# A change to a kernel

A Trainium2 kernel in raw Bass. Each change is traced through the code before it is run; then its result is given, and at the end why.

## The inputs

From the reference program:

~~~python
kernel_name = 'mk_xattn_ffn_d4_seqx_r8_77b4ba'
~~~

The reference program's inputs, by name, type and shape:

~~~text
x: float32 [16, 64, 512]
ctx_4096: float32 [16, 64, 512]
mask_1x1xSxS2_ff0: float32 [1, 1, 64, 64]
L0_xattn_Wq: float32 [64, 64]
L0_xattn_bq: float32 [64]
L0_xattn_Wk: float32 [64, 64]
L0_xattn_bk: float32 [64]
L0_xattn_Wv: float32 [64, 64]
L0_xattn_bv: float32 [64]
L0_xattn_Wo: float32 [64, 64]
L0_xattn_bo: float32 [64]
L0_ffn_A: float32 [8, 16, 512]
L0_ffn_B: float32 [8, 512, 16]
L0_ffn_Wr: float32 [8, 512]
L0_ffn_br: float32 [8]
L1_xattn_Wq: float32 [1536, 512]
L1_xattn_Wk: float32 [384, 512]
L1_xattn_Wv: float32 [384, 512]
L1_xattn_Wo: float32 [512, 1536]
L1_ffn_A: float32 [4, 16, 512]
L1_ffn_B: float32 [4, 512, 16]
L1_ffn_Wr: float32 [4, 512]
L2_xattn_q_proj_w: float32 [4096, 512]
L2_xattn_k_proj_w: float32 [1024, 512]
L2_xattn_v_proj_w: float32 [1024, 512]
L2_xattn_o_proj_w: float32 [512, 4096]
L2_xattn_q_norm_w: float32 [128]
L2_xattn_k_norm_w: float32 [128]
L2_ffn_W_base: float32 [512, 512]
L2_ffn_b_base: float32 [512]
L2_ffn_W_router: float32 [8, 512]
L2_ffn_b_router: float32 [8]
L2_ffn_lora_A: float32 [8, 512, 16]
L2_ffn_lora_B: float32 [8, 16, 512]
L3_xattn_Wq: float32 [512, 4096]
L3_xattn_Wk: float32 [512, 1024]
L3_xattn_Wv: float32 [512, 1024]
L3_xattn_Wo: float32 [4096, 512]
L3_xattn_q_norm_w: float32 [128]
L3_xattn_k_norm_w: float32 [128]
L3_ffn_weight_packed: int32 [4096, 32]
L3_ffn_weight_scales: float32 [4096]
L3_ffn_weight_zeros: float32 [4096]
L3_ffn_bias: float32 [512]
~~~

## The kernel

This version passes the check below. Parts that the changes do not touch are left out, as marked.

~~~python
from contextlib import ExitStack
import numpy as np
import concourse.bass as bass
from concourse import mybir
ALU = mybir.AluOpType
ACT = mybir.ActivationFunctionType
AX = mybir.AxisListType
F32 = mybir.dt.float32
F32R = mybir.dt.float32r
I32 = mybir.dt.int32
P = 128
D = 512
KD = D // P
B, S = 16, 64
T = B * S // P
HG = 4
NB = 2
W0 = 16
H0 = 8
PAD0 = W0 // 2
KW = D + W0
# ... lines 22 to 44 left out
def build(nc, a):
# ... lines 46 to 48 left out
    F0 = Experts(8, 16, False, 2, 0)
# ... lines 50 to 54 left out
    steps0 = [(p, w) for p in range(2) for w in range(W0)]
    direct = lambda p, w: w >= W0 - 2 or (p == 0 and w < 2)
# ... lines 57 to 69 left out
    with ExitStack() as ctx:
        used = nc.sbuf_usable_end - nc.sbuf_bytes_remaining
        def at(name, shape, dt, offset):
            n = int(np.prod(shape[1:])) * 4
            return nc.alloc_sbuf_tensor_at(name, shape, dt, offset=offset), offset + (n + 31) // 32 * 32
# ... lines 75 to 79 left out
        w_at = o
# ... lines 81 to 109 left out
        xn = [None, None]
        for s in range(2):
            xn[s], o = at(f"xn{s}", [P, D], F32, o)
        bias, o = at("bias_rows", [P, D], F32, o)
        bias_at = o
        o += 256
        work = o
        qkh = [None, None]; vh = [None] * 4; vl = [None] * 4
        sq, o = at("squares", [P, QC], F32, work)
# ... lines 119 to 123 left out
        qT, o = at("qT", [P, HG * P], F32, o)
        kT, o = at("kT", [P, 2 * P], F32, o)
# ... lines 126 to 136 left out
        assert o <= nc.sbuf_usable_end, o - nc.sbuf_usable_end
        lr, o = at("low_logits", [P, T, 136], F32, work)
        gated, o = at("gated", [P, T, P], F32, o)
        gT, o = at("gatedT", [P, T, P], F32, o)
        Bf, o = at("expert_out", [P, D], F32, o)
        z, o = at("z", [P, T, 8], F32, o)
        z2, o = at("z2", [P, T, 8], F32, o)
        z3, o = at("z3", [P, T, 8], F32, o)
        zr, o = at("zr", [P, T], F32, o)
        zs, o = at("zs", [P, T], F32, o)
        zt, o = at("zt", [P, T], F32, o)
        pair, o = at("pairs", [P, T, 8, 8], F32, o)
        pair2, o = at("pairs2", [P, T, 4, 4], F32, o)
        gates, o = at("gates", [P, T, 8], F32, o)
        assert o <= nc.sbuf_usable_end
        packed, o = at("packed", [P, 4, 256], I32, wo_at)
        low4, o = at("low4", [P, 4, 256], I32, o)
        wdq, o = at("w_dequant", [P, 4, 8, 32, 2], F32, o)
        assert o <= w_end
        wsc, o = at("w_scales", [P, 4, 8], F32, bias_at)
        wze, o = at("w_zeros", [P, 4, 8], F32, o)
# ... lines 158 to 163 stand in the diff
        v0_at = o
        V0, o = at("v_padded", [P, T, KW], F32, o)
        o_l0, _ = at("o_l0", [P, T, D], F32, o)
        K0, o = at("k_padded", [P, T, KW], F32, o)
        E0, o = at("head_sum", [P, 2, 32], F32, o)
        w0, o = at("w_l0", [P, 4, P], F32, o)
        b0, o = at("b_l0", [P, 4], F32, o)
# ... lines 171 to 189 stand in the diff
            ps[name] = ctx.enter_context(nc.psum_tensor("ps_" + name, [P, 512], F32))
        sems = {}
        def sem(name):
            if name not in sems:
                sems[name] = ctx.enter_context(nc.semaphore(name))
            return sems[name]
        STEP = {
            "pe": ["kv_mm", "q_mm", "qkT_mm", "s_mm", "pT_mm", "av_mm", "y_mm"],
            "act": ["v_hi", "qT_ev", "exp", "pT_hi", "oT_hi", "squared"],
            "dve": ["v_lo", "hat", "hat_k", "kT_ev", "smax", "ssub", "ssum", "srec", "prob", "pT_lo", "oT_lo", "x_add", "sumsq", "meansq"],
            "pool": ["rnorm"],
        }
        block = ctx.enter_context(nc.Block())
        def prime(eng, who):
            for name in STEP[who]:
                eng.sem_inc(sem(name), START)
        def tile_of(H, k, t, s):
            return H[:, k, 2 * t:2 * t + 2, :, s].rearrange("p b j -> p (b j)")
        def row(t3, i):
            return t3[:, bass.ds(i, 1), :].rearrange("p a b -> p (a b)")
        def bh_rows(t):
            r = 32 * (t % 4) + 16 * (t // 4)
            return slice(r, r + 16)
        e_bank = lambda j: ps[("s", "pT", "oT")[j % 3]]
        out_bank = lambda t: ps[("s", "pT", "oT", "y")[t % 4]]
        def lr_bank(t, cols):
            return ps["kT"][:, 256 * t:256 * t + cols] if t < 2 else ps[("s", "pT")[t % 2]][:, 0:cols]
        def dense_bank(t):
            return ps["qT"] if t == 0 else ps[("y", "oT", "kT")[(t - 1) % 3]]
        def norm_bank(phase, t):
            if phase % 2:
                return ps[("q", "kv")[t % 2]]
            return ps[("s", "pT", "qT", "kT", "s", "pT", "s", "pT")[t]]
        @block.sync
        def _(sp):
            sp.dma_start(w0[:, :, :], a["w0"]).then_inc(sem("w0_in"), 16)
            sp.dma_start(b0[:, :], a["b0"]).then_inc(sem("b0_in"), 16)
            for h in range(T // 2):
                sp.dma_start(ctxn[:, 2 * h:2 * h + 2, :], a["ctx"][2 * h * P:2 * (h + 1) * P, :].rearrange("(t p) d -> p t d", p=P))\
                    .then_inc(sem(f"ctx_in{h}"), 16)
            sp.dma_start(E0[:, :, :], a["head_sum"]).then_inc(sem("e_in"), 16)
# ... lines 231 to 237 left out
            sp.dma_start(bias[:, :], a["f2_bias"].partition_broadcast(P)).then_inc(sem("small_in"), 16)
# ... lines 239 to 248 left out
            def load_group(l, g, name):
                for c in range(KD):
                    load(c, l.c0 + g * CHUNKS + c, a[name + "_qkv"][bass.ds(g, 1), c].rearrange("o p n -> (o p) n"))
                for c in range(2):
                    load(c, l.c0 + g * CHUNKS + KD + c,
                         a[name + "_o"][bass.ds(g, 1), :, c * STG:c * STG + l.o_cols(c)].rearrange("o p n -> (o p) n"))
            for c in range(2):
                load(c, F0.c0 + c, a["f0_ar"][c])
            sp.wait_ge(sem("pads"), 2)
            for t in range(T):
                sp.wait_ge(sem("v_ev"), t + 1)
                for k in range(4):
                    sp.dma_start(Vb[bh_rows(t), 2 * k:2 * k + 2, :], V0[32 * k:32 * k + 32, t, :]).then_inc(sem("vb_in"), 16)
            for c in range(2, KD):
                load(c, F0.c0 + c, a["f0_ar"][c])
# ... lines 264 to 273 left out
            for g in range(0, L1.groups):
                load_group(L1, g, "l1")
            load_experts(F1, a["f1_ar"])
            sp.wait_ge(sem("x_add"), L1.end)
            sp.dma_start(Bf[0:F1.er, :], a["f1_b"]).then_inc(sem("ff_in"), 16)
            for g in range(0, L2.groups):
                load_group(L2, g, "l2")
            load_experts(F2, a["f2_ar"])
            sp.wait_ge(sem("x_add"), L2.end)
            sp.dma_start(Bf[:, :], a["f2_b"]).then_inc(sem("ff_in"), 16)
            for g in range(0, L3.groups):
                load_group(L3, g, "l3")
            sp.wait_ge(sem("bias_add"), T)
            sp.dma_start(bias[:, :], a["f3_bias"].partition_broadcast(P)).then_inc(sem("bias_in"), 16)
            sp.wait_ge(sem("y_mm"), L3.end - T)
            sp.dma_start(packed[:, :, :], a["packed"].rearrange("(t p) c -> p t c", p=P)).then_inc(sem("pk_in"), 16)
            for t in range(T):
                sp.wait_ge(sem("dense_add"), T + t + 1)
                sp.dma_start(a["out"][t * P:(t + 1) * P, :], X[:, t, :]).then_inc(sem("out"), 16)
            sp.wait_ge(sem("out"), 16 * T)
# ... lines 294 to 300 stand in the diff
                    pe.matmul(out, sh, mh, start=(k == 0), stop=False)
                    pe.matmul(out, sh, ml, start=False, stop=False)
                    last = pe.matmul(out, sl, mh, start=False, stop=(k == n - 1))
                return last
            def norm_T(phase, t):
                pe.wait_ge(sem("ln_xn"), phase * T + t + 1)
                last_user = t - 2 if phase % 2 or t >= 6 else t - 4
                if last_user >= 0:
                    pe.wait_ge(sem("ln_lo"), (phase - 1) * T + last_user + 1)
                bank = norm_bank(phase, t)
                for k in range(KD):
                    last = pe.transpose(bank[:, k * P:(k + 1) * P], xn[t % 2][:, k * P:(k + 1) * P], ident[:, :])
# ... lines 313 to 349 stand in the diff
                    if direct(p, w):
                        pe.wait_ge(sem("pv"), j + 1)
                    else:
                        pe.wait_ge(sem("pair"), pair_no[j] + 1)
                    for d in range(4):
                        if j == W0:
                            pe.wait_ge(sem("acc_ev"), d + 1)
                        pe.matmul(ps_acc[:, d, :], ident[:, :], prod_of[j % RING][:, d, :], start=(w == 0),
                                  stop=(w == W0 - 1), skip_group_check=True).then_inc(sem("acc_mm"), 1)
                def weight_sum(w):
                    pe.wait_ge(sem("e_exp"), w + 1)
                    pe.matmul(ps["y"][:, :], ident[:, :], dots[:, w, :], start=(w == 0), stop=(w == W0 - 1),
                              skip_group_check=True).then_inc(sem("e_sum"), 1)
                def out(t):
                    pe.wait_ge(sem(f"o_in{t}"), 64)
                    if t >= 4:
                        pe.wait_ge(sem("x_l0"), t - 3)
                    pe.matmul(out_bank(t)[:, :], w0[:, 3, :], o_l0[:, t, :], start=True, stop=True).then_inc(sem("y_l0"), 1)
                pe.wait_ge(sem("small_in"), SMALL)
                pe.wait_ge(sem("e_cast"), 1)
                for j in added:
                    if j == W0:
                        for w in range(W0 // 2, W0):
                            weight_sum(w)
                    add_products(j)
                    if j < W0 and added.index(j) < W0 // 2:
# ... lines 376 to 381 left out
            def dequantised_T(k):
                pe.wait_ge(sem("wdq"), 2)
                bank = ps[("qT", "kT", "s", "pT")[k]]
                wk = wdq[:, :, :, :, :].rearrange("p t g j e -> p t (g j e)")
                for o_ in range(4):
                    last = pe.transpose(bank[:, o_ * P:(o_ + 1) * P], wk[:, o_, k * P:(k + 1) * P], ident[:, :])
                last.then_inc(sem("wdq_T"), 1)
            def experts(f, phase, index, x_done, part=None):
# ... lines 390 to 395 left out
                products = lambda t, c: [(tile_of(HTh, k, t, 1), tile_of(HTl, k, t, 1), wh[:, k, c], wl[:, k, c])
                                         for k in range(KD)]
                def low_rank(t):
                    if cols:
# ... lines 400 to 402 left out
                        passes(lr_bank(t, cols), products(t, slice(off, off + cols)))\
                            .then_inc(sem("lr_mm"), 1)
                def dense(t):
                    if off:
# ... lines 407 to 409 left out
                        elif t == 1:
                            pe.wait_ge(sem("x_add"), x_done)
                        elif t == 3 and f is not None:
                            pe.wait_ge(sem("lr_ev"), index * T + 2)
                        passes(dense_bank(t)[:, :], products(t, slice(0, D))).then_inc(sem("dense_mm"), 1)
                def gates_T(h):
                    pe.wait_ge(sem("gated"), 2 * index + h + 1)
                    for j in range(4):
                        last = pe.transpose(ps[("qT", "kT")[h]][0:f.er, j * P:j * P + P],
                                            gated[:, 4 * h + j, 0:f.er], ident[:, :])
                    last.then_inc(sem("gT_mm"), 1)
                def expand(t):
# ... lines 422 to 424 left out
                    pe.matmul(ps[("oT", "y", "q", "kv")[t % 4]][:, :], gT[0:f.er, t, :], Bf[0:f.er, :],
# ... lines 426 to 437 left out
                elif index == 0:
# ... lines 439 to 471 left out
            def attention(l, phase, fill):
                d, cols = l.d, l.cols
                def project(n, t, slot, g):
# ... lines 475 to 479 left out
                    for j in range(l.tiles):
# ... lines 481 to 484 left out
                        last = passes(ps["kv"][:, j * 2 * d:(j + 1) * 2 * d],
                                      [(st_(HTh, k), st_(HTl, k), WQh[slot][:, k, HG * d:cols],
                                        WQl[slot][:, k, HG * d:cols]) for k in range(KD)])
                    last.then_inc(sem("kv_mm"), 1)
# ... lines 489 to 493 left out
                def transpose_qk(n):
# ... lines 495 to 498 left out
                    for h in range(HG):
                        pe.transpose(ps["qT"][0:d, h * P:(h + 1) * P], hat[:, h * d:(h + 1) * d], ident[:, :])
                    for j in range(l.tiles):
                        last = pe.transpose(ps["kT"][0:d, j * P:(j + 1) * P],
                                            hat[:, (HG + j) * d:(HG + j + 1) * d], ident[:, :])
                    last.then_inc(sem("qkT_mm"), 1)
                def scores(n):
# ... lines 506 to 508 left out
                    for hp in range(2):
                        for b in range(NB):
                            c = (hp * NB + b) * l.keys
                            last = pe.matmul(ps["s"][:, c:c + l.keys], qT[0:d, (b * 2 + hp) * P:(b * 2 + hp + 1) * P],
                                             kT[0:d, b * l.keys:(b + 1) * l.keys], start=True, stop=True)
                    last.then_inc(sem("s_mm"), 1)
                def transpose_p(n):
                    pe.wait_ge(sem("prob"), n + 1)
                    pe.wait_ge(sem("pT_lo"), n)
                    if l.tiles == 2:
                        for b in range(NB):
                            for hp in range(2):
                                c = (hp * NB + b) * P
                                last = pe.transpose(ps["pT"][:, (b * 2 + hp) * P:(b * 2 + hp + 1) * P],
                                                    sc[:, c:c + P], ident[:, :])
                    else:
                        for hp in range(2):
                            last = pe.transpose(ps["pT"][:, hp * P:(hp + 1) * P], sc[:, hp * P:(hp + 1) * P],
                                                ident[:, :])
                    last.then_inc(sem("pT_mm"), 1)
                def values(n, v):
# ... lines 530 to 532 left out
                    if l.tiles == 2:
                        for b in range(NB):
                            c = slice(b * 2 * P, (b + 1) * 2 * P)
                            last = passes(ps["oT"][0:d, c], [(vh[v][:, b * d:(b + 1) * d], vl[v][:, b * d:(b + 1) * d],
                                                              pTh[:, c], pTl[:, c])])
                    else:
                        last = passes(ps["oT"][0:d, :], [(vh[v][:, 0:d], vl[v][:, 0:d], pTh[:, :], pTl[:, :])])
                    last.then_inc(sem("av_mm"), 1)
# ... lines 541 to 566 left out
                for i in range(0, l.groups // 2):
                    for s in range(2 * T):
# ... lines 569 to 582 left out
                        if s < 2 * T - 2:
                            full_step()
                            continue
# ... lines 586 to 610 left out
            experts(F0, 1, 0, 0)
# ... lines 612 to 620 left out
        def _(act):
            prime(act, "act")
            act.sem_inc(sem("dots_ev"), 2)
# ... lines 624 to 634 left out
            def cut_experts(f, only=None):
                n = f.cols + (D if f.dense else 0)
                for c in range(KD) if only is None else (only,):
                    cut_hi(c, f.c0 + c, WQh[f.slot][:, c, 0:n], P, n)
            def cut_chunk(l, c, slot, g=None):
                k = l.c0 + c + (0 if g is None else g * CHUNKS)
                if c < KD:
                    cut_hi(c, k, WQh[slot][:, c, 0:l.cols], P, l.cols)
                else:
                    n = l.o_cols(c - KD)
                    cut_hi(c, k, WOh[slot][:, 2 * (c - KD):2 * (c - KD) + n // D, :].rearrange("p h n -> p (h n)"),
                           P, n)
            def norm_x(phase, t):
                act.wait_ge(sem("ln_shift"), 2 * phase + t // 4 + 1)
                if t >= 2:
                    act.wait_ge(sem("ln_T"), (phase - 1) * T + t - 1)
                act.activation(xn[t % 2][:, :], X[:, t, :], ACT.Identity, bias=shift[:, t:t + 1],
                               scale=rstd[:, t:t + 1]).then_inc(sem("ln_xn"), 1)
            def norm_hi(phase, t):
                act.wait_ge(sem("ln_T"), (phase - 1) * T + t + 1)
                copy(HTh[:, :, 2 * t:2 * t + 2, :, 1], norm_bank(phase, t)[:, :].rearrange("p (k b j) -> p k b j", k=KD, b=NB))\
# ... lines 656 to 672 stand in the diff
                def first_weights(w):
                    if w < 6:
                        act.wait_ge(sem("e_sub"), w // 2 + 1)
                    else:
                        act.wait_ge(sem("e_sub_pool"), w - 5)
                    if w >= 3:
                        act.wait_ge(sem("pv"), w - 2)
                    exp_of(w, e_bank(w)[:, :]).then_inc(sem("e_ps"), 1)
                    exp_of(w, dots[:, w, :]).then_inc(sem("e_exp"), 1)
                def second_weights(w):
                    act.wait_ge(sem("e_exp"), w + 1)
                    act.wait_ge(sem("pv"), W0 + w - 2)
                    copy(e_bank(W0 + w)[:, :], dots[:, w, :]).then_inc(sem("e_ps"), 1)
                def acc_out(d):
                    act.wait_ge(sem("acc_mm"), 4 * (added.index(W0) - 1) + d + 1)
                    copy(o_bh[:, d, :], ps_acc[:, d, :]).then_inc(sem("acc_ev"), 1)
                for w in range(W0):
                    dots_out(w)
                    if w == 2:
                        act.wait_ge(sem("small_in"), SMALL)
                        copy(ident_r[:, :], ident[:, :]).then_inc(sem("e_cast"), 1)
                    if 4 <= w < 4 + KD:
                        cut_experts(F0, w - 4)
                for w in range(W0):
                    first_weights(w)
                for w in range(W0):
# ... lines 699 to 705 left out
            def experts(f, phase, cuts):
# ... lines 707 to 715 left out
                def gates_T(h):
                    act.wait_ge(sem("gT_mm"), 2 * index + h + 1)
                    copy(gT[0:f.er, 4 * h:4 * h + 4, :].rearrange("p t n -> p (t n)"),
                         ps[("qT", "kT")[h]][0:f.er, :]).then_inc(sem("gT_ev"), 1)
# ... lines 720 to 750 left out
            def dequantised_hi(k):
                act.wait_ge(sem("wdq_T"), k + 1)
                copy(WQh[1][:, k, 0:D], ps[("qT", "kT", "s", "pT")[k]][:, :]).then_inc(sem("wdq_hi"), 1)
            def attention(l, f, phase):
                d = l.d
                def v_and_squares(n, v):
                    act.wait_ge(sem("kv_mm"), n + 1)
                    act.wait_ge(sem("av_mm"), n - 3)
                    kv = ps["kv"][:, 0:l.tiles * 2 * d].rearrange("p (j c) -> p j c", j=l.tiles)
                    if l.norm_eps is not None:
                        act.wait_ge(sem("sumsq"), n - NORM0)
                        act.activation(sq[:, HG * d:(HG + l.tiles) * d].rearrange("p (j c) -> p j c", j=l.tiles),
                                       kv[:, :, 0:d], ACT.Square)
                    copy(vh[v][:, 0:l.tiles * d].rearrange("p (j c) -> p j c", j=l.tiles), kv[:, :, d:2 * d])\
# ... lines 765 to 768 left out
                def qT_out(n):
                    act.wait_ge(sem("qkT_mm"), n + 1)
                    act.wait_ge(sem("s_mm"), n)
                    copy(qT[0:d, :].rearrange("p (b h q) -> p h b q", b=NB, h=HG),
                         ps["qT"][0:d, :].rearrange("p (h b q) -> p h b q", h=HG, b=NB)).then_inc(sem("qT_ev"), 1)
# ... lines 774 to 777 left out
                def pT_out(n):
                    act.wait_ge(sem("pT_mm"), n + 1)
                    act.wait_ge(sem("av_mm"), n)
                    if l.tiles == 2:
                        copy(pTh[:, :], ps["pT"][:, :]).then_inc(sem("pT_hi"), 1)
                    else:
                        for b in range(NB):
                            last = copy(pTh[b * S:(b + 1) * S, b * 2 * P:(b + 1) * 2 * P],
                                        block_of(b))
                        last.then_inc(sem("pT_hi"), 1)
                def block_of(b):
                    return ps["pT"][b * S:(b + 1) * S, 0:2 * P]
                by_head = lambda v: v[0:d, :].rearrange("p (h b q) -> p b h q", h=HG, b=NB)
                from_batch = lambda v: v[0:d, :].rearrange("p (b h q) -> p b h q", b=NB, h=HG)
                def oT_out(n):
                    act.wait_ge(sem("av_mm"), n + 1)
                    act.wait_ge(sem("y_mm"), n)
                    if not l.packed:
                        copy(by_head(oTh), from_batch(ps["oT"])).then_inc(sem("oT_hi"), 1)
                        return
                    copy(by_head(oTh)[:, :, 0:3], from_batch(ps["oT"])[:, :, 0:3])
                    for c in range(3):
                        last = copy(oTh[d:P, c * P:(c + 1) * P].rearrange("p (b q) -> p b q", b=NB), tail_of(c))
                    last.then_inc(sem("oT_hi"), 1)
                def tail_of(c):
                    return ps["oT"][c * 32:(c + 1) * 32, :].rearrange("p (b h q) -> p h b q", b=NB, h=HG)[:, 3]
# ... lines 804 to 815 left out
                for i in range(0, l.groups // 2):
                    for s in range(2 * T):
# ... lines 818 to 840 left out
                        if 0 <= c < CHUNKS:
# ... lines 842 to 845 left out
                            else:
# ... lines 847 to 849 left out
                                if c < KD and f is not None:
                                    if i > last_i - 1:
                                        act.wait_ge(sem("y_mm"), n - 1)
                                        cut_experts(f, c)
# ... lines 854 to 885 left out
            experts(F0, 1, cuts)
# ... lines 887 to 900 left out
        def _(pool):
# ... lines 902 to 912 left out
            def cut_experts(f, chunks=range(KD)):
                n = f.cols + (D if f.dense else 0)
                for c in chunks:
                    cut_lo(c, f.c0 + c, WQl[f.slot][:, c, 0:n], WQh[f.slot][:, c, 0:n], P, n)
# ... lines 917 to 925 left out
            def norm_rstd(phase, h):
                tt = slice(4 * h, 4 * h + 4)
                pool.wait_ge(sem("ln_mv"), phase * T + 4 * h + 4)
                if phase:
                    pool.wait_ge(sem("ln_xn"), (phase - 1) * T + 4 * h + 4)
                pool.tensor_scalar(ve[:, tt], mv[:, tt, 1], LNEPS, None, ALU.add).then_inc(sem("ln_ve"), 1)
                pool.tensor_scalar(mneg[:, tt], mv[:, tt, 0], -1.0, None, ALU.mult).then_inc(sem("ln_ve"), 1)
                pool.wait_ge(sem("ln_ve"), 4 * phase + 2 * h + 2)
                pool.tensor_tensor(rstd[:, tt], ve[:, tt], mhalf[:, 0:4], ALU.pow).then_inc(sem("ln_rstd"), 1)
                pool.wait_ge(sem("ln_rstd"), 2 * phase + h + 1)
                pool.tensor_tensor(shift[:, tt], mneg[:, tt], rstd[:, tt], ALU.mult).then_inc(sem("ln_shift"), 1)
            def attention(l, f, phase):
# ... lines 938 to 948 left out
                for i in range(0, l.groups // 2):
                    for s in range(2 * T):
# ... lines 951 to 956 left out
                                norms(n + 2)
                        c = s % T - 1
                        if 0 <= c < CHUNKS:
                            slot = slots[(s // T + 1) % 2]
                            if s < T:
                                cut_chunk(l, c, slot, i * 2 + 1)
                            else:
                                if i < last_i:
                                    cut_chunk(l, c, slot, i * 2 + 2)
                                if c < KD and f is not None:
                                    if i > last_i - 1:
                                        cut_experts(f, (c,))
                        if s == 2 * T - 4:
                            if i > last_i - 1:
                                norm_rstd(phase + 1, 0)
                norm_rstd(phase + 1, 1)
            def add_bias(phase, tiles):
                for t in tiles:
                    pool.wait_ge(sem("ln_xn"), phase * T + t + 1)
# ... lines 976 to 982 stand in the diff
            def pair_sum(j):
                pool.wait_ge(sem("pv"), j + 2)
                even, odd = prod_of[j % RING], prod_of[j % RING + 1]
                pool.tensor_tensor(even[:, :, :], even[:, :, :], odd[:, :, :], ALU.add).then_inc(sem("pair"), 1)
            def over_sum(k):
                pool.wait_ge(sem("acc_ev"), 2 * k + 2)
                pool.wait_ge(sem("rec"), 1)
                oo = o_bh[:, 2 * k:2 * k + 2, :]
                pool.tensor_tensor(oo, oo, rec[:, :].unsqueeze(1).to_broadcast([P, 2, D]), ALU.mult).then_inc(sem("o_first"), 1)
            for j in pair_no:
                if j == W0 + 10:
                    over_sum(0)
                    over_sum(1)
                pair_sum(j)
            norm_rstd(1, 0)
            norm_rstd(1, 1)
            def cut_ctx(c):
                pool.wait_ge(sem("ctx_hi"), c + 1)
                sub(HTl[:, c, :, :, 0], ctxT[:, c, :].rearrange("p (b j) -> p b j", b=B),
# ... lines 1002 to 1031 left out
        def _(dve):
# ... lines 1033 to 1050 left out
            def windowed_attention():
                for pad in (K0, V0):
                    dve.memset(pad[:, :, 0:PAD0], 0.0)
                    dve.memset(pad[:, :, PAD0 + D:KW], 0.0).then_inc(sem("pads"), 1)
                dve.memset(mx0[:, :], -3.0e38).then_inc(sem("max_l0"), 1)
                dve.wait_ge(sem("b0_in"), 16)
                def v_out(t):
                    dve.wait_ge(sem("l0_mm"), 2 * t + 2)
                    dve.tensor_scalar(V0[:, t, PAD0:PAD0 + D], ps[("q", "kv", "s", "qT", "kT", "pT")[(2 * t + 1) % 6]][:, :],
                                      b0[:, 2:3], None, ALU.add).then_inc(sem("v_ev"), 1)
                def norm_x(t):
                    dve.wait_ge(sem("ln_shift"), t // 4 + 1)
                    if t >= 2:
                        dve.wait_ge(sem("l0_mm"), 2 * T + t - 1)
                    dve.tensor_scalar(xn[t % 2][:, :], X[:, t, :], mv[:, t, 0:1], rstd[:, t:t + 1],
                                      ALU.subtract, ALU.mult).then_inc(sem("ln_xn"), 1)
                for t in range(T):
                    if t < 4:
                        v_out(t)
                    dve.wait_ge(sem(f"x_in{t // 2}"), 16)
                    stats(t)
                    if t == 3:
                        mean_var(0, 0)
                    elif t == 5:
                        v_out(4)
                        v_out(5)
                        norm_x(0)
                        norm_x(1)
                    elif t == 7:
                        mean_var(0, 1)
                        v_out(6)
                        v_out(7)
# ... lines 1083 to 1111 stand in the diff
                        mx0[:, :].unsqueeze(1).to_broadcast([P, 2, D])).then_inc(sem("e_sub"), 1)
                def weighted(j):
                    p, w = steps0[j]
                    dve.wait_ge(sem("e_ps"), j + 1)
                    if j >= RING:
                        name, count = released[j - RING]
                        dve.wait_ge(sem(name), count)
                    dve.tensor_tensor(prod_of[j % RING][:, :, :], e_bank(j)[:, :].unsqueeze(1).to_broadcast([P, 4, D]),
                                      Vb[:, 4 * p:4 * p + 4, w:w + D], ALU.mult).then_inc(sem("pv"), 1)
                def over_sum(k):
                    dve.wait_ge(sem("acc_mm"), 4 * (len(added) - 1) + 2 * k + 2)
                    dve.tensor_tensor(o_bh[:, 4 + 2 * k:6 + 2 * k, :], ps_acc[:, 2 * k:2 * k + 2, :],
                                      rec[:, :].unsqueeze(1).to_broadcast([P, 2, D]), ALU.mult).then_inc(sem("o_last"), 1)
                def x_update(t):
                    dve.wait_ge(sem("y_l0"), t + 1)
                    dve.scalar_tensor_tensor(X[:, t, :], out_bank(t)[:, :], b0[:, 3:4], X[:, t, :], ALU.add, ALU.add)\
                        .then_inc(sem("x_l0"), 1)
                def stats_l0(t):
                    dve.wait_ge(sem("x_l0"), t + 1)
                    stats(t)
                dve.wait_ge(sem("vb_in"), 16 * 4 * T)
                for j in range(2 * W0):
                    weighted(j)
                    if j == W0 + 6:
                        dve.wait_ge(sem("e_sum"), W0)
# ... lines 1137 to 1149 left out
            def gating(f, index, h, meanwhile=lambda: None):
                e = f.e
                tt = slice(4 * h, 4 * h + 4)
# ... lines 1153 to 1155 left out
                logits = lr[:, tt, f.er:f.er + e]
                over_e = lambda v: v[:, tt].unsqueeze(2).to_broadcast([P, 4, e])
                zv, ev, wv, gv = z[:, tt, 0:e], z2[:, tt, 0:e], z3[:, tt, 0:e], gates[:, tt, 0:e]
                pv, qv = pair[:, tt, 0:e, 0:e], pair2[:, tt, :, :]
                r1, s1, t1 = zr[:, tt], zs[:, tt], zt[:, tt]
                as_j = lambda v: v.unsqueeze(2).to_broadcast([P, 4, e, e])
                as_e = lambda v: v.unsqueeze(3).to_broadcast([P, 4, e, e])
                if index != 1:
                    link(dve.tensor_tensor(zv, logits, rb[index // 2][:, 0:e].unsqueeze(1).to_broadcast([P, 4, e]), ALU.add))
                if index == 0:
# ... lines 1166 to 1169 left out
                    link(dve.tensor_reduce(s1, ev, AX.X, ALU.add))
                    link(dve.reciprocal(t1, s1))
                    link(dve.scalar_tensor_tensor(gv, ev, e * 32.0 / 16.0, over_e(zt), ALU.mult, ALU.mult))
                elif index == 1:
# ... lines 1174 to 1177 left out
                    link(dve.tensor_tensor(qv, qv,
                                           tri[:, :].rearrange("p (a b) -> p a b", a=e).unsqueeze(1).to_broadcast([P, 4, e, e]),
                                           ALU.mult))
                    link(dve.tensor_tensor(pv, pv, qv, ALU.add))
                    link(dve.tensor_reduce(wv, pv, AX.X, ALU.add))
                    meanwhile()
                    dve.wait_ge(sem("gate_exp"), 2 + h + 1)
                    link(dve.scalar_tensor_tensor(ev, wv, 1.5, ev, ALU.is_lt, ALU.mult))
                    link(dve.tensor_reduce(s1, ev, AX.X, ALU.add))
                    link(dve.reciprocal(t1, s1))
                    link(dve.scalar_tensor_tensor(gv, ev, 4.0, over_e(zt), ALU.mult, ALU.mult))
                else:
# ... lines 1190 to 1192 left out
                    link(dve.tensor_reduce(wv, pv, AX.X, ALU.add))
                    link(dve.tensor_scalar(wv, wv, 1.0, None, ALU.is_lt))
                    dve.tensor_reduce(r1, wv, AX.X, ALU.add)
                    link(dve.tensor_tensor(ev, wv, zv, ALU.mult))
                    link(dve.tensor_reduce(s1, ev, AX.X, ALU.add))
                    link(dve.reciprocal(t1, r1))
                    link(dve.scalar_tensor_tensor(s1, s1, -1.0, t1, ALU.add, ALU.mult))
                    link(dve.tensor_tensor(ev, zv, over_e(zs), ALU.subtract))
                    link(dve.tensor_scalar(gv, ev, 0.0, None, ALU.max))
                dve.tensor_tensor(gated[:, tt, 0:f.er].rearrange("p t (e r) -> p t e r", e=e),
                                  lr[:, tt, 0:f.er].rearrange("p t (e r) -> p t e r", e=e),
                                  gv.unsqueeze(3).to_broadcast([P, 4, e, f.r]), ALU.mult).then_inc(sem("gated"), 1)
            def dense_add(n_dense, tiles):
                for t in tiles:
                    dve.wait_ge(sem("dense_mm"), n_dense + t + 1)
                    dve.wait_ge(sem("bias_add"), n_dense + t + 1)
                    dve.tensor_tensor(X[:, t, :], X[:, t, :], dense_bank(t)[:, :], ALU.add)\
                        .then_inc(sem("dense_add"), 1)
            def experts(f, phase):
                index = (phase - 1) // 2
                dense = (lambda *tiles: dense_add(0, tiles)) if f.dense else (lambda *tiles: None)
                def x_update(t):
                    dve.wait_ge(sem("ff_mm"), index * T + t + 1)
                    dve.tensor_tensor(X[:, t, :], X[:, t, :], ps[("oT", "y", "q", "kv")[t % 4]][:, :], ALU.add)\
# ... lines 1217 to 1256 left out
            def attention(l, norm_w, phase, dequantise=None):
                d, keys = l.d, l.keys
                nq = HG + l.tiles
                def v_rest(n, v):
                    dve.wait_ge(sem("v_hi"), n + 1)
                    kv = ps["kv"][:, 0:l.tiles * 2 * d].rearrange("p (j c) -> p j c", j=l.tiles)
                    sub(vl[v][:, 0:l.tiles * d].rearrange("p (j c) -> p j c", j=l.tiles), kv[:, :, d:2 * d],
                        vh[v][:, 0:l.tiles * d].rearrange("p (j c) -> p j c", j=l.tiles).bitcast(F32))\
                        .then_inc(sem("v_lo"), 1)
                def sum_squares(n):
# ... lines 1267 to 1270 left out
                    dve.tensor_reduce(ss[:, 0:nq], sq[:, 0:nq * d].rearrange("p (h c) -> p h c", h=nq), AX.X, ALU.add)\
# ... lines 1272 to 1274 left out
                    dve.tensor_scalar(ms[:, 0:nq], ss[:, 0:nq], 1.0 / d, l.norm_eps, ALU.mult, ALU.add)\
                        .then_inc(sem("meansq"), 1)
                def hats(n, p):
# ... lines 1278 to 1280 left out
                    kv = ps["kv"][:, 0:l.tiles * 2 * d].rearrange("p (j c) -> p j c", j=l.tiles)[:, :, 0:d]
                    k_out = qkh[p][:, HG * d:nq * d].rearrange("p (j c) -> p j c", j=l.tiles)
                    if l.norm_eps is None:
                        dve.tensor_copy(k_out, kv).then_inc(sem("hat_k"), 1)
                        dve.tensor_copy(qkh[p][:, 0:HG * d], ps["q"][:, 0:HG * d]).then_inc(sem("hat"), 1)
                    else:
                        dve.wait_ge(sem("rnorm"), n - NORM0 + 1)
                        dve.tensor_tensor(k_out, kv, rs[:, HG:nq].unsqueeze(2).to_broadcast([P, l.tiles, d]), ALU.mult)\
                            .then_inc(sem("hat_k"), 1)
                        dve.tensor_tensor(qkh[p][:, 0:HG * d].rearrange("p (h c) -> p h c", h=HG),
                                          ps["q"][:, 0:HG * d].rearrange("p (h c) -> p h c", h=HG),
                                          rs[:, 0:HG].unsqueeze(2).to_broadcast([P, HG, d]), ALU.mult)\
                            .then_inc(sem("hat"), 1)
                def kT_out(n):
                    dve.wait_ge(sem("qkT_mm"), n + 1)
                    dve.wait_ge(sem("s_mm"), n)
                    src = ps["kT"][0:d, 0:l.tiles * P]
                    if norm_w is None:
                        dve.tensor_copy(kT[0:d, 0:l.tiles * P], src).then_inc(sem("kT_ev"), 1)
                    else:
                        dve.tensor_scalar(kT[0:d, 0:l.tiles * P], src, norm_w, None, ALU.mult).then_inc(sem("kT_ev"), 1)
# ... lines 1302 to 1304 left out
                def score_rest(n):
                    dve.wait_ge(sem("s_mm"), n + 1)
                    dve.wait_ge(sem("pT_mm"), n)
                    if l.masked:
                        dve.scalar_tensor_tensor(s3, p3, l.scale, mask[:, :].unsqueeze(1).to_broadcast([P, 4, keys]),
                                                 ALU.mult, ALU.add).then_inc(sem("masked"), 1)
# ... lines 1311 to 1317 left out
                def probs(n):
                    dve.wait_ge(sem("exp"), n + 1)
                    dve.tensor_reduce(ssum[:, :], s3, AX.X, ALU.add).then_inc(sem("ssum"), 1)
# ... lines 1321 to 1323 left out
                    dve.tensor_tensor(s3, s3, over_k(srec), ALU.mult).then_inc(sem("prob"), 1)
                def pT_rest(n):
                    dve.wait_ge(sem("pT_hi"), n + 1)
                    if l.tiles == 2:
                        sub(pTl[:, :], ps["pT"][:, :], pTh[:, :].bitcast(F32)).then_inc(sem("pT_lo"), 1)
                    else:
                        for b in range(NB):
                            c = slice(b * 2 * P, (b + 1) * 2 * P)
                            r = slice(b * S, (b + 1) * S)
                            last = sub(pTl[r, c], ps["pT"][r, 0:2 * P], pTh[r, c].bitcast(F32))
                        last.then_inc(sem("pT_lo"), 1)
                by_head = lambda v: v[0:d, :].rearrange("p (h b q) -> p b h q", h=HG, b=NB)
                from_batch = lambda v: v[0:d, :].rearrange("p (b h q) -> p b h q", b=NB, h=HG)
                def oT_rest(n):
                    dve.wait_ge(sem("oT_hi"), n + 1)
                    if not l.packed:
                        sub(by_head(oTl), from_batch(ps["oT"]), by_head(oTh).bitcast(F32)).then_inc(sem("oT_lo"), 1)
                        return
                    sub(by_head(oTl)[:, :, 0:3], from_batch(ps["oT"])[:, :, 0:3], by_head(oTh)[:, :, 0:3].bitcast(F32))
                    for c in range(3):
                        out, hi = [v[d:P, c * P:(c + 1) * P].rearrange("p (b q) -> p b q", b=NB) for v in (oTl, oTh)]
                        last = sub(out, tail_of(c), hi.bitcast(F32))
                    last.then_inc(sem("oT_lo"), 1)
                def tail_of(c):
                    return ps["oT"][c * 32:(c + 1) * 32, :].rearrange("p (b h q) -> p h b q", b=NB, h=HG)[:, 3]
                def x_update(n, t):
                    dve.wait_ge(sem("y_mm"), n + 1)
                    dve.tensor_tensor(X[:, t, :], X[:, t, :], ps["y"][:, :], ALU.add).then_inc(sem("x_add"), 1)
# ... lines 1352 to 1368 left out
                for i in range(0, l.groups // 2):
                    for s in range(2 * T):
# ... lines 1371 to 1392 left out
                        if s < 2 * T - 2:
# ... lines 1394 to 1402 left out
                            continue
# ... lines 1404 to 1425 left out
            def dequantised_lo(k):
                dve.wait_ge(sem("wdq_hi"), k + 1)
                sub(WQl[1][:, k, 0:D], ps[("qT", "kT", "s", "pT")[k]][:, :], WQh[1][:, k, 0:D].bitcast(F32))\
                    .then_inc(sem("wdq_lo"), 1)
            def dequantise(step):
# ... lines 1431 to 1434 left out
                elif step == 1:
                    dve.tensor_scalar(packed[:, :, :], packed[:, :, :], 4, 15, ALU.logical_shift_right, ALU.bitwise_and)\
                        .then_inc(sem("nibbles"), 1)
                elif step < 4:
                    nib = (low4, packed)[step - 2]
                    dve.wait_ge(sem("nibbles"), step - 1)
                    dve.tensor_tensor(wdq[:, :, :, :, step - 2], nib[:, :, :].rearrange("p t (g c) -> p t g c", g=8),
                                      wsc[:, :, :].unsqueeze(3).to_broadcast(shape), ALU.mult).then_inc(sem("wdq_mul"), 1)
                else:
                    dve.wait_ge(sem("wdq_mul"), step - 3)
                    w = wdq[:, :, :, :, step - 4]
                    dve.tensor_tensor(w, w, wze[:, :, :].unsqueeze(3).to_broadcast(shape), ALU.add).then_inc(sem("wdq"), 1)
# ... lines 1447 to 1449 left out
            experts(F0, 1)
            attention(L1, None, 2)
            experts(F1, 3)
            for j in range(2):
                dve.tensor_tensor(kw[:, j:j + 1], knorm[:, 2 * j:2 * j + 1], knorm[:, 2 * j + 1:2 * j + 2], ALU.mult)\
# ... lines 1455 to 1466 left out
def kernel(**inputs):
# ... lines 1468 to 1496 left out
    w0 = {n: pair_rows(v["L0_xattn_W" + n]) for n in "qkvo"}
    b0 = {n: np.tile(v["L0_xattn_b" + n], 2) for n in "qkvo"}
    w0["v"], b0["v"], w0["o"] = w0["v"][:, by_head], b0["v"][by_head], w0["o"][by_head]
    arrays = {
# ... lines 1501 to 1506 left out
        "head_sum": head,
        "w0": np.ascontiguousarray(np.stack([w0[n] for n in "qkvo"], 1)),
        "b0": np.ascontiguousarray(np.stack([b0[n] for n in "qkvo"], 1)),
# ... lines 1510 to 1542 left out
~~~

## The check

Each version is built for the chip and then run in the instruction-level simulator with its race detector on. The run must end, and the outputs must be finite and agree with the reference within bounds. A version can fail by a data race, a semaphore race, a deadlock, NaN or inf, wrong values, a read of memory that it has not written, or a refusal by the build. The simulator fills memory that was never written with NaN and refuses most reads of bytes that still belong to an earlier tile.

## Change 1, to the kernel above

~~~diff
--- before.py
+++ after.py
@@ -158,6 +158,7 @@
         WQh[2], o = at("f0_hi", [P, KD, F0.cols], F32R, w_at)
         WQl[2], o = at("f0_lo", [P, KD, F0.cols], F32R, o)
         ctxn, _ = at("ctxn", [P, T, D], F32, o)
+        o_bh_at = o
         o_bh, o = at("o_by_head", [P, HD, D], F32, o)
         assert o <= wo0_at
         ctxT, o = at("ctxT", [P, KD, B * S], F32, wo0_at)
@@ -171,19 +172,26 @@
         assert o <= w_end
         dots, o = at("dots", [P, W0, D], F32, HT_at)
         Vb, o = at("v_by_head", [P, HD, KW], F32, o)
-        pairs_at = [o, o + 4 * 2 * D]
-        assert o + 2 * 4 * 2 * D <= w_at
-        q0, o = at("q_l0", [P, T, D], F32, work)
-        pairs_at += [o, o + 4 * 2 * D]
-        mx0, o = at("max_l0", [P, D], F32, o + 2 * 4 * 2 * D)
+        ht_rest = o
+        qk_v = [None] * 4; qk_p = [None, None]
+        for s in (1, 3):
+            qk_v[s], o = at(f"prods{s}", [P, 3, D], F32, o)
+        assert o <= w_at
+        q0, o = at("q_l0", [P, 3, D], F32, work)
+        qk_p[0], o = at("prods_of_first0", [P, 3, D], F32, o)
+        for s in (0, 2):
+            qk_v[s], o = at(f"prods{s}", [P, 2, D], F32, o)
+        qk_p[1], _ = at("prods_of_first1", [P, 3, D], F32, o_bh_at)
+        slot_bytes = 4 * 4 * D
+        assert o <= work + 3 * slot_bytes
+        mx0, o = at("max_l0", [P, D], F32, work + 3 * slot_bytes)
         rec, o = at("rec_l0", [P, D], F32, o)
         assert o <= nc.sbuf_usable_end
-        pair_of = [at(f"prods{s}", [P, 2, D], F32, pairs_at[s])[0] for s in range(4)]
-        qk_prod = [pair_of[t // 2][:, t % 2, :] for t in range(T)]
-        slot_bytes = 4 * 4 * D
-        prod_at = (work, work + slot_bytes, pairs_at[0], pairs_at[2], v0_at, v0_at + slot_bytes)
+        prod_at = (work, work + slot_bytes, work + 2 * slot_bytes, ht_rest, v0_at, v0_at + slot_bytes)
         prod_of = [at(f"pv_prod{s}", [P, 4, D], F32, prod_at[s])[0] for s in range(RING)]
         with nc.psum_tensor("ps_acc", [P, 4, 512], F32) as ps_acc:
+            pass
+        with nc.psum_tensor("ps_q_l0", [P, 5, 512], F32) as ps_q_l0:
             pass
         ps = {}
         for name in ("q", "kv", "qT", "kT", "s", "pT", "oT", "y"):
@@ -294,7 +302,6 @@
         @block.tensor
         def _(pe):
             prime(pe, "pe")
-            pe.sem_inc(sem("sum_mm"), 4)
             def passes(out, groups):
                 n = len(groups)
                 for k, (sh, sl, mh, ml) in enumerate(groups):
@@ -313,37 +320,44 @@
                 last.then_inc(sem("ln_T"), 1)
             def windowed_attention():
                 banks = ("q", "kv", "s", "qT", "kT", "pT")
+                def evicted(m):
+                    pe.wait_ge(sem("v_ev" if m % 2 else "l0_ev"), m // 2 + 1)
                 pe.wait_ge(sem("w0_in"), 16)
-                for m in range(3 * T):
-                    t = m // 2 if m < 2 * T else m - 2 * T
+                for m in range(2 * T):
+                    t = m // 2
                     if m >= 6:
-                        if m % 2 == 0 or m - 6 >= 2 * T:
-                            pe.wait_ge(sem("l0_ev"), (m - 6) // 2 + 1 if m - 6 < 2 * T else m - 5 - T)
-                        else:
-                            pe.wait_ge(sem("v_ev"), (m - 6) // 2 + 1)
-                    if m < 2 * T:
-                        if m % 4 == 0:
-                            pe.wait_ge(sem(f"ctx_in{t // 2}"), 16)
-                        j, moving = 1 + m % 2, ctxn[:, t, :]
+                        evicted(m - 6)
+                    if m % 4 == 0:
+                        pe.wait_ge(sem(f"ctx_in{t // 2}"), 16)
+                    pe.matmul(ps[banks[m % 6]][:, :], w0[:, 1 + m % 2, :], ctxn[:, t, :], start=True, stop=True)\
+                        .then_inc(sem("l0_mm"), 1)
+                for t in range(T):
+                    pe.wait_ge(sem("ln_xn"), t + 1)
+                    if t >= 2:
+                        evicted((11, 12, 13, 15, 10, 14)[t - 2])
+                    out_q = ps[("y", "oT", "pT")[t]][:, :] if t < 3 else ps_q_l0[:, t - 3, :]
+                    pe.matmul(out_q, w0[:, 0, :], xn[t % 2][:, :], start=True, stop=True).then_inc(sem("l0_mm"), 1)
+                def head_sums(w):
+                    bank = ps[("y", "oT")[w % 2]]
+                    if w < 2:
+                        pe.wait_ge(sem("l0_ev"), T + w + 1)
                     else:
-                        pe.wait_ge(sem("ln_xn"), t + 1)
-                        j, moving = 0, xn[t % 2][:, :]
-                    pe.matmul(ps[banks[m % 6]][:, :], w0[:, j, :], moving, start=True, stop=True).then_inc(sem("l0_mm"), 1)
-                def head_sums(w, h, m):
-                    pe.wait_ge(sem("prod"), w * (T // 2) + (m + 1))
-                    if m == 0:
-                        pe.wait_ge(sem("dots_ev"), w + 1)
-                    for e in range(2):
-                        t = 2 * m + e
+                        pe.wait_ge(sem("max_l0"), w)
+                    def head_sum(t, moving, first):
                         c = 32 * (t % 4)
-                        last = pe.matmul(ps[("y", "oT")[h]][c:c + 32, :], E0[:, t // 4, :], qk_prod[t],
-                                         start=(t < 4), stop=(t >= 4))
+                        return pe.matmul(bank[c:c + 32, :], E0[:, t // 4, :], moving, start=first, stop=not first)
+                    for k in range(2):
+                        pe.wait_ge(sem("prod_v"), 2 * w + k + 1)
+                        for e in range(2 + k):
+                            last = head_sum(3 + 2 * k + e, qk_v[(2 * w + k) % 4][:, e, :], 2 * k + e < 4)
+                        last.then_inc(sem("sum_mm"), 1)
+                    pe.wait_ge(sem("prod_p"), w + 1)
+                    for t in range(3):
+                        last = head_sum(t, qk_p[w % 2][:, t, :], False)
                     last.then_inc(sem("sum_mm"), 1)
                 pe.wait_ge(sem("e_in"), 16)
-                for i in range(0, W0 // 2):
-                    for h in range(2):
-                        for m in range(T // 2):
-                            head_sums(i * 2 + h, h, m)
+                for w in range(W0):
+                    head_sums(w)
                 pe.wait_ge(sem("dots_ev"), W0 + 2)
                 def add_products(j):
                     p, w = steps0[j]
@@ -656,17 +670,16 @@
                     .then_inc(sem("ln_hi"), 1)
             def windowed_attention():
                 act.wait_ge(sem("b0_in"), 16)
-                for m in range(3 * T):
-                    t = m // 2 if m < 2 * T else m - 2 * T
-                    j = 1 + m % 2 if m < 2 * T else 0
-                    if j == 2:
-                        continue
-                    dst = (q0[:, t, :], K0[:, t, PAD0:PAD0 + D])[j]
-                    act.wait_ge(sem("l0_mm"), m + 1)
-                    act.activation(dst, ps[("q", "kv", "s", "qT", "kT", "pT")[m % 6]][:, :], ACT.Identity, bias=b0[:, j:j + 1])\
+                for t in range(T):
+                    act.wait_ge(sem("l0_mm"), 2 * t + 1)
+                    act.activation(K0[:, t, PAD0:PAD0 + D], ps[("q", "s", "kT")[t % 3]][:, :], ACT.Identity,
+                                   bias=b0[:, 1:2]).then_inc(sem("l0_ev"), 1)
+                for t in range(3):
+                    act.wait_ge(sem("l0_mm"), 2 * T + t + 1)
+                    act.activation(q0[:, t, :], ps[("y", "oT", "pT")[t]][:, :], ACT.Identity, bias=b0[:, 0:1])\
                         .then_inc(sem("l0_ev"), 1)
                 def dots_out(w):
-                    act.wait_ge(sem("sum_mm"), w * (T // 2) + (T // 2 + 4))
+                    act.wait_ge(sem("sum_mm"), 3 * w + 3)
                     copy(dots[:, w, :], ps[("y", "oT")[w % 2]][:, :]).then_inc(sem("dots_ev"), 1)
                 def exp_of(w, out):
                     return act.activation(out, dots[:, w, :], ACT.Exp, scale=float(HD) ** -0.5)
@@ -976,7 +989,14 @@
                     pool.tensor_tensor(X[:, t, :], X[:, t, :], bias[:, :], ALU.add).then_inc(sem("bias_add"), 1)
             norm_rstd(0, 0)
             norm_rstd(0, 1)
-            cut_experts(F0)
+            pool.wait_ge(sem("l0_ev"), T + 3)
+            pool.wait_ge(sem("pads"), 2)
+            for w in range(W0):
+                if w >= 2:
+                    pool.wait_ge(sem("sum_mm"), 3 * (w - 2) + 3)
+                pool.tensor_tensor(qk_p[w % 2][:, :, :], q0[:, :, :], K0[:, 0:3, w:w + D], ALU.mult).then_inc(sem("prod_p"), 1)
+                if w >= W0 - KD - 2 and w < W0 - 2:
+                    cut_experts(F0, (w - W0 + KD + 2,))
             pool.wait_ge(sem("max_l0"), W0 + 1)
             for w in range(6, W0):
                 sub(dots[:, w, :], dots[:, w, :], mx0[:, :]).then_inc(sem("e_sub_pool"), 1)
@@ -1083,29 +1103,26 @@
                 for t in range(2, T):
                     norm_x(t)
                 dve.wait_ge(sem("pads"), 2)
-                dve.wait_ge(sem("l0_ev"), 2 * T)
+                dve.wait_ge(sem("l0_ev"), T)
                 def running_max(w):
                     dve.wait_ge(sem("dots_ev"), w + 3)
                     dve.wait_ge(sem("max_l0"), w + 1)
-                    dve.tensor_tensor(mx0[:, :], mx0[:, :], dots[:, w, :], ALU.max).then_inc(sem("max_l0"), 1)
-                def products(w, m):
-                    dve.wait_ge(sem("sum_mm"), w * (T // 2) + (m + 1))
-                    tt = slice(2 * m, 2 * m + 2)
-                    dve.tensor_tensor(pair_of[m][:, :, :], q0[:, tt, :], K0[:, tt, bass.ds(w, D)],
-                                      ALU.mult).then_inc(sem("prod"), 1)
-                for w in range(2):
-                    for m in range(T // 2):
-                        products(w, m)
-                for i in range(1, W0 // 2):
-                    for h in range(2):
-                        for m in range(T // 2):
-                            products(i * 2 + h, m)
-                            if m == 0:
-                                running_max(i * 2 + (h - 2))
+                    dve.tensor_tensor(mx0[:, :], mx0[:, :], ps[("y", "oT")[w % 2]][:, :], ALU.max).then_inc(sem("max_l0"), 1)
+                def products(w, k):
+                    tt = slice(3 + 2 * k, 5 + 3 * k)
+                    if w == 0:
+                        dve.wait_ge(sem("l0_mm"), 2 * T + 5 + 3 * k)
+                    elif w >= 2:
+                        dve.wait_ge(sem("sum_mm"), 3 * (w - 2) + k + 1)
+                    dve.scalar_tensor_tensor(qk_v[(2 * w + k) % 4][:, :, :], ps_q_l0[:, 2 * k:2 * k + 2 + k, :], b0[:, 0:1],
+                                             K0[:, tt, w:w + D], ALU.add, ALU.mult).then_inc(sem("prod_v"), 1)
+                for w in range(W0):
+                    for k in range(2):
+                        products(w, k)
+                        if w >= 2 and k == 0:
+                            running_max(w - 2)
                 running_max(W0 - 2)
-                dve.wait_ge(sem("dots_ev"), W0 + 2)
-                dve.wait_ge(sem("max_l0"), W0)
-                dve.tensor_tensor(mx0[:, :], mx0[:, :], dots[:, W0 - 1, :], ALU.max).then_inc(sem("max_l0"), 1)
+                running_max(W0 - 1)
                 dve.wait_ge(sem("max_l0"), W0 + 1)
                 for w in range(0, 6, 2):
                     sub(dots[:, w:w + 2, :], dots[:, w:w + 2, :],
~~~

### Trace

1. The diff in order.
 - SBUF layout: `o_bh_at` recorded. `prods1/3` ([P,3,D]) follow `Vb`. `q0` shrinks to 3 tiles, and `prods_of_first0` and `prods0/2` ([P,2,D]) follow it. `prods_of_first1` goes on `o_bh_at`, `mx0` is re-placed, and `prod_at` entries 2 and 3 swap.
 - PSUM: `ps_q_l0` takes 5 banks, aliased like `ps_acc`.
 - PE: the priming of `sum_mm` is gone; projections are rerouted and `head_sums(w)` is rewritten.
 - ACT: evicts 8 K tiles and 3 q tiles; `dots_out` waits `3 * w + 3`.
 - Pool: products of tiles 0..2, with `cut_experts(F0)` spread over w=10..13.
 - DVE: products of tiles 3..7 from PSUM, and a running max from PSUM.

2. Space. `tile_of` implies HTh and HTl of 4·16·64·2·4 = 32768 bytes each, 65536 together. `dots` takes 32768 and `Vb` 8·528·4 = 16896, so `ht_rest` is at 49664. Two slots of 6144 end at 61952, if `w_at` follows HT directly. Even counted that way the assert holds, with 3584 to spare. The RING slot there is 8192, ending at 57856. The work area holds 6144 + 6144 + 2·4096 = 20480, under 24576. `mx0` lands at work+24576, where the old sum 16384+8192 put it. `prods_of_first1` is 6144 inside the 16384 of `o_bh`. No overflow.

3. Bank aliasing. `ps_acc` is closed before `ps_q_l0` opens, so both start at the first bank: `ps_q_l0[:, 0..4]` = q, kv, qT, kT, s. Are the q outputs safe against K/V results?
 - K/V m uses banks (q, kv, s, qT, kT, pT)[m%6]: m=10 kT, 11 pT, 12 q, 13 kv, 14 s, 15 qT.
 - q tile t=2 goes to pT and waits `evicted(11)`. t=3 to q waits 12; t=4 to kv, 13; t=5 to qT, 15; t=6 to kT, 10; t=7 to s, 14. All six match.
 - t=0 and t=1 use y and oT, fresh.
 - `evicted` uses `v_ev` for odd m and `l0_ev` for even, at m//2+1. ACT's K bank is ("q","s","kT")[t%3], equal to banks[2t%6]. Each wait names the right reader.

4. Can startup lock? q t=2 needs `v_ev` 6; DVE ran `v_out(5)` before `norm_x(0)`. t=4 and t=5 need `v_ev` 7 and 8; `v_out(6)` and `v_out(7)` precede `norm_x(2)`. `norm_x(t)` waits `l0_mm` 2T+t-1, which is q matmul t-2. ACT's q evictions wait 17, 18, 19. Pool waits `l0_ev` 11 = 8+3. Everything is reached.

5. DVE products. w=0, k=0: `l0_mm` ≥ 21 means q tiles 0..4 are done, and it reads `ps_q_l0[:, 0:2]` = tiles 3,4 against K0 3:5. k=1: ≥ 24, reads 2:5 = tiles 5..7 against K0 5:8. Meanwhile PE may write qT, kT, s during k=0, which are other banks. The operands are one PSUM input, one SBUF input and an fp32 [P,1] scalar. The Trainium skill allows VectorE at most one PSUM tensor input, and pointer scalars do not count, so the instruction is legal. (q+b)·K is the old value, and `b0_in` was waited earlier on DVE.

6. Slots: (2w+k)%4 gives 0,1 for even w and 2,3 for odd, with shapes 2,3,2,3 matching. At w=2, k=0, `sum_mm` ≥ 1 is the reader of w=0, k=0; k=1 waits 2. At w=15 the waits are 40 and 41, which are the w=13 readers. Pool at w=2 waits 3, at w=15 waits 42. The three increments per w match. Dropping the old +4 leaves no printed wait that counts it.

7. Accumulation order: does a start clear a live sum? Order t=3,4,5,6 with start at partitions 96,0,32,64; then t=7 (2k+e=4) adds at 96, then t=0,1,2 add at 0,32,64. The Trainium skill puts the zero region at bank × written quadrant, so four starts touch four separate quadrants. E0 index t//4 follows t. Each quadrant gets exactly its two tiles.

8. Banks y/oT reuse. `head_sums(0)` waits `l0_ev` 9 (y read), w=1 waits 10 (oT read). For w≥2, `max_l0` ≥ w: the memset gives 1 and `running_max(w-2)` makes it w. That max itself waits `dots_ev` w+1, which is 2 primed plus ACT's copy of w-2. So ACT and DVE never read the bank together, and PE writes after both. At the end, `max_l0` reaches 17 = W0+1, as Pool and DVE expect.

9. Can the delayed `cut_experts(F0)` deadlock? The staging depth is left out; take two, the tight case suggested by two early loads. ACT after `dots_out(6)` cuts chunk 2, needing Pool's chunk 0, cut after its product w=10. That product waits `sum_mm` 27, `head_sums(8)`. This needs `max_l0` 8, `running_max(6)`, `dots_ev` 9, which `dots_out(6)` has already given. Its other inputs need only w=6 sums. Chunk 3: after `dots_out(7)`, Pool w=11 waits 30, `head_sums(9)`, needing `running_max(7)`, already supplied. A narrow margin, but the chain ends both times.

10. DVE order at w: product k=0, `running_max(w-2)`, product k=1. The max needs `head_sums(w-2)`, whose `prod_v` and `prod_p` come from earlier trips. No cycle.

11. `qk_p[1]` lies over `ctxn` and `o_bh`. Pool's first write (w=1) follows `l0_ev` 11, hence `l0_mm` 19, past the last ctxn matmul at 16. o_bh is written by ACT only after `acc_mm`, later on PE than every head sum. Is `ctxn` read elsewhere? No printed line does. q0 and K0 are written by ACT before `l0_ev` 11; pads are covered by `pads` 2.

12. Handing over to the PV phase. `weighted(0)` overwrites q0 and `qk_p[0]`. It waits `e_ps`, behind `e_sub`, behind `max_l0` 17, behind `dots_ev` 18, behind `sum_mm` 48, behind `prod_p` 16. So Pool's last q0 read and PE's last product read are over. `add_products(0)` writes ps_acc banks after `pv` 1, later than DVE's last `ps_q_l0` read. `e_bank(0)` = s is written by ACT after `e_sub`, which is also later.

13. The swap puts RING slot 3 in the HT rest. Its last user there is j=27, the odd half of a pair, read by Pool in `pair_sum(26)`. Pool's `cut_ctx` writes come later on Pool's queue and on the same partitions. Between the two Pool waits in `norm_rstd(1, 0)` for `ln_ve`, raised by its own instructions after `pair_sum(26)`, so that read is over. Later DVE writes follow PE's `pair` wait. K0's bytes pass to `o_l0` by a DMA whose waits are left out, but o needs all sums.

14. Weighing: no fault found in the printed lines. The riskiest new access is PE's overwrite of y/oT while ACT and DVE both read them, closed by `pe.wait_ge(sem("max_l0"), w)`. Next comes the late F0 cut, closed by `dots_out` preceding the cut in ACT's loop. The residual risk is hidden waits on `l0_ev` or on staging. The forecast is a pass.

Verdict before the run: it passes the check (chance of passing: 87 in 100).

### Result

The version passed the check. It also gave the right result on a Trainium2 chip.

## Why change 1 passed

A near version failed with a data race:

~~~text
RaceCondition: Single-core race (core 0)
WRITE(prods_of_first1_141) without proper synchronization with prior op READ(v_padded_127) that updates vb_in to 16, but this WRITE only waited on vb_in >= 0. The prior op is SDMA packets on HWDGE queue of SP (qSPDynamicHW) engines 0,1,2,3,4,5,6,7,8,9,10,11,12,13,14,15 (#19 on engine 0).
Prior Instruction I-174 :  SP DMACopy wait:S[v_ev]>=1 out=[dt.float32@v_by_head_134_set:[[4224, 16], [528, 2], [1, 528]]] in=[dt.float32@v_padded_127_set:[[4224, 32], [1, 1], [1, 528]]] queue=qSPDynamicHW mode=Copy oob_is_err=True cce_op=AluOpType.bypass single_packet=False ant_dge_precooked=False  update:S[vb_in]+=16
[cut]
~~~

From that version to this one:

~~~diff
--- before.py
+++ after.py
@@ -159,4 +159,5 @@
         WQl[2], o = at("f0_lo", [P, KD, F0.cols], F32R, o)
         ctxn, _ = at("ctxn", [P, T, D], F32, o)
+        o_bh_at = o
         o_bh, o = at("o_by_head", [P, HD, D], F32, o)
         assert o <= wo0_at
@@ -181,5 +182,5 @@
         for s in (0, 2):
             qk_v[s], o = at(f"prods{s}", [P, 2, D], F32, o)
-        qk_p[1], _ = at("prods_of_first1", [P, 3, D], F32, v0_at)
+        qk_p[1], _ = at("prods_of_first1", [P, 3, D], F32, o_bh_at)
         slot_bytes = 4 * 4 * D
         assert o <= work + 3 * slot_bytes
~~~

The easiest place to break is where the second Pool product buffer, `qk_p[1]`, lives. Pool first writes it at w=1, where no `sum_mm` wait applies, so `pool.wait_ge(sem("l0_ev"), T + 3)` and the `pads` wait are all that the change puts in front, after the waits of the two `norm_rstd` calls. At `o_bh_at` the 6144 bytes lie over the start of `ctxn`. Its last reader is the projection matmul that raises `l0_mm` to 16. ACT's third q eviction waits `l0_mm` 19 before raising `l0_ev` to 11, so every `ctxn` read is over. The next owner, `o_bh`, is written by ACT only after `acc_mm`, which PE raises after all head sums.

The near version placed the same buffer at `v0_at`, over `V0`. SP copies `V0` into `Vb` by DMAs counted on `vb_in`. The message names I-174, such a copy, as the prior read, and says the write of `prods_of_first1` waited only on `vb_in >= 0`. No Pool wait ahead of that write reaches `vb_in`: the K and q evictions say nothing about those copies. The differing line `qk_p[1], _ = at("prods_of_first1", [P, 3, D], F32, o_bh_at)` moves the buffer to bytes whose readers the existing `l0_ev` wait covers. The DVE products that do reuse `v0_at` come after `dve.wait_ge(sem("vb_in"), 16 * 4 * T)`. The deciding rule, that an engine's overwrite of an SP DMA's source needs a wait that reaches the DMA's completion, comes from the message; the orderings come from the code.

The trace in hindsight. The forecast was right. Step 11 decided it: the first write at w=1 follows `l0_ev` 11, hence `l0_mm` 19, past the last `ctxn` matmul at 16. Step 14 ranked the y/oT overwrite as riskiest and did not mention the `o_bh_at` placement, though step 11 had closed it. Step 9 rested on a guessed staging depth of two, step 2 on a layout inferred from `tile_of`, and step 13 on left-out lines for `o_l0`. The pass settles, for the simulator, the doubts about hidden `l0_ev` waits and staging; the separate chip run gave the right result.

To carry over. When a scratch buffer is laid over a dead tensor, list that tensor's last readers, DMAs included, and check that the first writer's waits reach their completion. Here waits that covered the readers of `ctxn` did not cover the DMA readers of `V0`.
